# A change to a kernel

A Trainium2 kernel in raw Bass. Each change is traced through the code before it is run; then its result is given, and at the end why.

## The inputs

The reference program's inputs, by name, type and shape:

~~~text
x: float32 [6250, 48]
src: int32 [206250]
dst: int32 [206250]
edge_attr_40: float32 [206250, 40]
edge_weight: float32 [206250]
node_type_119: int32 [6250]
node_vec: float32 [6250]
L0_gnn_W1: float32 [48, 40]
L0_gnn_b1: float32 [48]
L0_gnn_W2: float32 [48, 48]
L0_gnn_b2: float32 [48]
L0_gnn_emb: float32 [119, 32]
L0_gnn_adaptW: float32 [32, 32]
L0_gnn_gamma: float32 [48]
L0_gnn_beta: float32 [48]
~~~

## The kernel

This version passes the check below. Parts that the changes do not touch are left out, as marked.

~~~python
import math
from contextlib import ExitStack
import concourse.bass as bass
from concourse import mybir
N, H, R, NEL, GE = 6250, 48, 40, 119, 32
E = 206250
P = 128
NB = -(-N // P)
T = 8
G = -(-E // (P * T))
EP = G * P * T
C = G * T
TBL = H + 1 + NEL
REC = H + 2
MW = H + 1
# ... lines 16 to 33 stand in the diff
    ctx = ExitStack()
    with ctx:
        def sb(name, shape, dt):
            return ctx.enter_context(nc.sbuf_tensor(name, shape, dt))
        def sem(name):
            return ctx.enter_context(nc.semaphore(name))
        bank4 = ctx.enter_context(nc.psum_tensor("banks0_3", [P, 4 * 512], f32))
        bank = [bank4[:, 512 * i:512 * (i + 1)] for i in range(4)] +\
# ... lines 42 to 51 stand in the diff
        tb = big1[:, :].bitcast(bf16).rearrange("p (b k c) -> p b k c", k=3, c=TBL)
        iota_f = sb("iota_f", [P, P], f32)
        iota_b = sb("iota_b", [P, P], bf16)
        iota_p = sb("iota_p", [P, 1], f32)
        ident_f = sb("ident_f", [P, P], f32)
        ident_b = sb("ident_b", [P, P], bf16)
        before_b = sb("before_b", [P, P], bf16)
        ones_b = sb("ones_b", [P, P], bf16)
        ones_f = sb("ones_f", [P, P], f32)
        row_i = sb("row_i", [P, 1], i32)
        row_a = sb("row_a", [P, 2], i32)
# ... lines 63 to 69 stand in the diff
        embt_s = sb("embt_s", [GE, NEL], f32)
        adwt_s = sb("adwt_s", [GE, GE], f32)
        pt_s = sb("pt_s", [GE, NEL], f32)
        at_s = sb("at_s", [NEL, NEL], f32)
        z_i = sb("z_i", [P, NB], i32)
        z_b = sb("z_b", [P, NB], bf16)
        z_f = sb("z_f", [P, NB], f32)
        at_r = sb("at_r", [NEL, NEL], f32)
        at3 = sb("at3", [NEL, 3, NEL], bf16)
        low_g = sb("low_g", [GP, GB], f32)
        high_g = sb("high_g", [GP, GB], f32)
# ... lines 81 to 87 stand in the diff
        digits = sb("digits", [NA * J, NBL], f32)
        base = sb("base", [P, NB + 1], f32)
        half_pi = sb("half_pi", [P, 1], f32)
        base_i = sb("base_i", [P, NB + 1], i32)
        first_c = sb("first_c", [P, NB], f32)
        last_c = sb("last_c", [P, NB], f32)
        tmp_i = sb("tmp_i", [P, NB], i32)
# ... lines 95 to 115 left out
        z_edge = sb("z_edge", [P, T], i32)
        zs = sb("zs", [P, T], f32)
        adapt = sb("adapt", [P, T], f32)
        junk = sb("junk", [P, T, NEL], f32)
        wm = sb("wm", [P, T], f32)
        gate_s = sb("gate_s", [P, T, H], f32)
# ... lines 122 to 143 stand in the diff
        sums = big1[:, 0:(NB + 1) * MW].rearrange("p (b c) -> p b c", c=MW)
        xn = big1[:, 2560:2560 + NB * H].rearrange("p (b c) -> p b c", c=H)
# ... lines 146 to 157 stand in the diff
            var_ready std_ready y_ready out_done""".split()
        s = {n: sem(n) for n in names}
# ... lines 160 to 165 stand in the diff
        block = ctx.enter_context(nc.Block())
        def over_last(ap, n):
            return ap.unsqueeze(ap.ndim).to_broadcast(list(ap.shape) + [n])
        def over_mid(ap, n):
# ... lines 170 to 203 stand in the diff
                    sp.dma_start(win_t[u][:, 0, :], table[bass.ds(low, P), :]).then_inc(win_in[u], 16)
                else:
                    if not first:
# ... lines 207 to 215 stand in the diff
                    group(0, u, True, low)
                with sp.Fori(1, HALF) as i:
                    for u, low in enumerate(lows(i)):
                        group(i, u, False, low)
            with sp.Else():
# ... lines 221 to 225 left out
            sp.wait_ge(s["table_out"], 16)
            sp.dma_start(xn, x.rearrange("(b p) c -> p b c", p=P)).then_inc(s["xn_in"], 16)
            sp.wait_ge(s["items_ready"], 1)
            for u in range(2):
                sp.wait_ge(rec_out[u], 16 * T * HALF)
# ... lines 231 to 233 left out
            def chunk(i, u, first, c):
                j = S3 * i + u
                if not first:
                    sp.wait_ge(s["part_psum"], j - S3 + 1)
                sp.dma_start(rec3[u][:, :, :],
                             sorted_rec[bass.ds(c * (P * K3), P * K3), :]
                             .rearrange("(p t) c -> p t c", t=K3)).then_inc(rec3_in[u], 16)
# ... lines 241 to 245 left out
            sp.wait_ge(s["y_ready"], 1)
            full = N // P
            sp.dma_start(out[0:full * P, :].rearrange("(b p) c -> p b c", p=P),
                         y2[:, 0:full, :]).then_inc(s["out_done"], 16)
            sp.dma_start(out[full * P:N, :], y2[0:N - full * P, full, :]).then_inc(s["out_done"], 16)
            sp.wait_ge(s["out_done"], 32)
        @block.gpsimd
        def _(pool):
            step = [0]
            def link(ins):
                step[0] += 1
                ins.then_inc(s["pool_step"], 1)
                pool.wait_ge(s["pool_step"], step[0])
            def iota(t, pattern, cm):
                link(pool.iota(t, pattern, base=0, channel_multiplier=cm, allow_small_or_imprecise_dtypes=True))
            iota(iota_f[:, :], [[1, P]], 0)
            iota(iota_b[:, :], [[1, P]], 0)
            iota(iota_p[:, :], [[0, 1]], 1)
# ... lines 264 to 269 stand in the diff
            link(pool.memset(half_pi[:, :], math.pi / 2))
            link(pool.memset(ident_f[:, :], 0.0))
            link(pool.memset(ident_b[:, :], 0.0))
            link(pool.memset(before_b[:, :], 1.0))
            for m in (ident_f, ident_b):
                link(pool.affine_select(out=m[:, :], in_=m[:, :], compare_op=ALU.not_equal, fill=1.0,
                                        base=0, pattern=[[-1, P]], channel_multiplier=1))
            link(pool.affine_select(out=before_b[:, :], in_=before_b[:, :], compare_op=ALU.is_gt, fill=0.0,
                                    base=0, pattern=[[1, P]], channel_multiplier=-1))
            pool.memset(w1bd[:, :], 0.0).then_inc(s["consts_ready"], 1)
            pool.memset(w2bd[:, :], 0.0).then_inc(s["consts_ready"], 1)
# ... lines 281 to 287 stand in the diff
            link(pool.tensor_tensor(xm_r, xm, part[0], ALU.subtract))
            link(pool.tensor_copy(part[1], xm_r))
            link(pool.tensor_tensor(xm_r, xm_r, part[1], ALU.subtract))
            pool.tensor_copy(part[2], xm_r).then_inc(s["split_ready"], 1)
            def gather(i, u):
                pool.wait_ge(idx_in[u], 16 * i + 16)
                pool.sem_inc(s["pool_turn"], 1)
# ... lines 295 to 298 left out
            def scatter(i, u):
                g = 2 * i + u
                pool.wait_ge(s["rec_ready"], g + 1)
                pool.wait_ge(s["side_ready"], g + 1)
                pool.wait_ge(s["pos_ready"], g + 1)
                pool.sem_inc(s["pool_turn"], 1)
# ... lines 305 to 311 stand in the diff
                with pool.Fori(0, HALF) as i:
                    scatter(i, 0)
# ... lines 314 to 324 left out
            pool.memset(big1[:, 0:(NB + 1) * MW], 0.0).then_inc(s["sums_zero"], 1)
# ... lines 326 to 330 left out
            def add_item(i, u, first, b):
# ... lines 332 to 335 left out
                pool.sem_inc(s["pool_turn"], 1)
                dest = big1[:, bass.ds(b * MW, MW)]
                pool.tensor_tensor(dest, dest, part3[u % 2][:, :], ALU.add).then_inc(s["part_added"], 1)
# ... lines 339 to 344 left out
        def _(act):
            act.wait_ge(s["consts_ready"], 2)
            for u in range(2):
                act.dma_start(w1bd[u * R:(u + 1) * R, u * H:(u + 1) * H], w1t).then_inc(s["consts_in"], 16)
                act.dma_start(w2bd[u * H:(u + 1) * H, u * H:(u + 1) * H], w2t).then_inc(s["consts_in"], 16)
                act.dma_start(b1c[u * H:(u + 1) * H, :], b1).then_inc(s["consts_in"], 16)
                act.dma_start(w2bd[2 * H:2 * H + 1, u * H:(u + 1) * H], b2).then_inc(s["consts_in"], 16)
            act.dma_start(embt_s[:, :], embt).then_inc(s["consts_in"], 16)
            act.dma_start(adwt_s[:, :], adaptwt).then_inc(s["consts_in"], 16)
            act.dma_start(gam[:, :], gamma.partition_broadcast(P)).then_inc(s["gb_in"], 16)
            act.dma_start(bet[:, :], beta.partition_broadcast(P)).then_inc(s["gb_in"], 16)
            act.wait_ge(s["pt_psum"], 1)
            act.activation(pt_s[:, :], bank[1][0:GE, 0:NEL], ACT.Copy).then_inc(s["pt_ready"], 1)
            act.wait_ge(s["at_psum"], 1)
            act.activation(at_s[:, :], bank[1][0:NEL, 128:128 + NEL], ACT.Copy).then_inc(s["at_ready"], 1)
            act.wait_ge(s["dist_clip"], 1)
# ... lines 361 to 367 stand in the diff
                    act.activation(tb[:, bass.ds(i * ZB + k, 1), :, MW:TBL].rearrange("p b k c -> p (b k) c"),
                                   bank[1 + k][:, 0:3 * NEL].rearrange("p (k c) -> p k c", k=3),
                                   ACT.Copy).then_inc(s["rows_ready"], 1)
# ... lines 371 to 388 stand in the diff
                act.activation(hid_s[0:2 * H, :], mlp_bank[0:2 * H, :], ACT.Silu,
                               bias=b1c[:, :]).then_inc(s["hid_ready"], 1)
                if again:
                    act.wait_ge(rec_out[u], P * i)
                act.activation(rec_t[u][:, :, H + 1], src_f[:, bass.ds(g * T, T)], ACT.Copy)\
# ... lines 394 to 400 left out
            def item(i, u, first):
# ... lines 402 to 405 left out
                act.activation(part3[u][:, :], bank[u][:, 0:MW], ACT.Copy).then_inc(s["part_ready"], 1)
# ... lines 407 to 415 left out
        def _(dve):
            step = [0]
            def link(ins):
                step[0] += 1
# ... lines 420 to 442 stand in the diff
            link(nc.vector.tensor_copy(row_af[:, :], row_a[:, :]))
            link(nc.vector.tensor_scalar(under_f[:, :, :], under_f[:, :, :], row_af[:, 0:1], None, ALU.is_gt))
            link(nc.vector.tensor_scalar(same_j[:, :], iota_f[:, 0:J], row_af[:, 1:2], None, ALU.is_equal))
            dve.wait_ge(s["dstg_in"], 16)
            link(nc.vector.tensor_reduce(low_g[:, :], dst_g, AX.X, ALU.min))
            link(nc.vector.tensor_reduce(high_g[:, :], dst_g, AX.X, ALU.max))
            link(nc.vector.tensor_scalar(low_g[:, :], low_g[:, :], float((NB - 1) * P), None, ALU.min))
            link(nc.vector.tensor_tensor(high_g[:, :], high_g[:, :], low_g[:, :], ALU.subtract))
            link(nc.vector.tensor_scalar(fits[:, :], high_g[:, :], float(P), None, ALU.is_lt))
            nc.vector.tensor_tensor(low_dg[:, :, :], over_last(low_g[:, :], GP), over_mid(ident_f[0:GP, 0:GP], GB),
# ... lines 453 to 462 stand in the diff
            dve.wait_ge(s["at_ready"], 1)
            link(nc.vector.tensor_copy(at3[:, 0, :], at_s[:, :]))
            link(nc.vector.tensor_tensor(at_r[:, :], at_s[:, :], at3[:, 0, :], ALU.subtract))
            link(nc.vector.tensor_copy(at3[:, 1, :], at_r[:, :]))
            link(nc.vector.tensor_tensor(at_r[:, :], at_r[:, :], at3[:, 1, :], ALU.subtract))
            nc.vector.tensor_copy(at3[:, 2, :], at_r[:, :]).then_inc(s["at3_ready"], 1)
            dve.wait_ge(s["zrow_in"], 16)
            dve.wait_ge(s["z_in"], 32)
            nc.vector.tensor_scalar(z_b[:, :], z_i[:, :], float(-ZBIAS), float(1 << ZSHIFT), ALU.add, ALU.mult)\
                .then_inc(s["zb_ready"], 1)
            def types(i, first):
                if not first:
                    dve.wait_ge(s["rows_psum"], ZB * i)
                nc.vector.tensor_scalar(zoh[:, :], zrow_i[:, bass.ds(i * (ZB * P), ZB * P)], iota_p[0:NEL, :],
                                        None, ALU.is_equal).then_inc(s["zoh_ready"], 1)
            types(0, True)
# ... lines 479 to 505 stand in the diff
            link(nc.vector.tensor_scalar(last_c[:, :], last_c[:, :], 1.0, None, ALU.add))
            link(nc.vector.tensor_tensor_scan(ends[:, :], ones_f[:, 0:NB], last_c[:, :], 0.0, ALU.mult, ALU.add))
            link(nc.vector.tensor_tensor(tmp_f[:, :], last_c[:, :], ends[:, :], ALU.subtract))
            link(nc.vector.tensor_tensor(first_c[:, :], first_c[:, :], tmp_f[:, :], ALU.add))
            link(nc.vector.memset(shift[:, :], 0.0))
            link(nc.vector.tensor_tensor(shift[:, 0:NB - 1], first_c[:, 1:NB], first_c[:, 0:NB - 1], ALU.subtract))
# ... lines 512 to 516 left out
            link(nc.vector.tensor_tensor(item_v[:, 1, :], item_v[:, 1, :], item_no[:, :], ALU.add))
            link(nc.vector.tensor_scalar(item_v[:, 1, :], item_v[:, 1, :], float(CH - 1), None, ALU.min))
            for w in range(2):
                nc.vector.tensor_tensor(item_dg[:, w], over_last(item_v[0:IP, w, :], IP),
                                        over_mid(ident_f[0:IP, 0:IP], IB), ALU.mult).then_inc(s["items_diag"], 1)
            dve.wait_ge(s["item_psum"], 2)
# ... lines 523 to 542 stand in the diff
                nc.vector.tensor_tensor(picked[:, :, :], place_bank, oh_hi[:, :, :], ALU.mult)\
                    .then_inc(s["place_picked"], 1)
                nc.vector.tensor_tensor(base[:, 0:NB], base[:, 0:NB], count_bank, ALU.add)\
                    .then_inc(s["base_moved"], 1)
                dve.wait_ge(s["place_picked"], g + 1)
                nc.vector.reduce_sum(place_f[:, :], picked[:, :, :], axis=AX.X).then_inc(s["place_f_ready"], 1)
                dve.wait_ge(s["place_f_ready"], g + 1)
                nc.vector.tensor_copy(place_i[:, :], place_f[:, :]).then_inc(s["place_i_ready"], 1)
                dve.wait_ge(s["place_i_ready"], g + 1)
                nc.vector.tensor_scalar(z_edge[:, :], place_i[:, :], ZSHIFT, None, ALU.arith_shift_right)\
                    .then_inc(s["z_ready"], 1)
                if again:
                    dve.wait_ge(rec_out[u], P * i)
                nc.vector.tensor_scalar(pos_t[u][:, :].bitcast(i32), place_i[:, :], (1 << ZSHIFT) - 1, None,
                                        ALU.bitwise_and).then_inc(s["pos_ready"], 1)
                dve.wait_ge(s["z_ready"], g + 1)
                nc.vector.tensor_scalar(zs[:, :], z_edge[:, :], float(ZBIAS), None, ALU.add)\
                    .then_inc(s["zs_ready"], 1)
            def two(ap):
                return ap.rearrange("p (k t) c -> p k t c", t=2)
            def message(g, i, u, again):
                dve.wait_ge(s["win_psum"], g + 1)
                dve.wait_ge(s["zs_ready"], g + 1)
                for t in range(T):
                    nc.vector.scalar_tensor_tensor(junk[:, t, :], iota_f[:, 0:NEL], zs[:, t:t + 1],
                                                   win_bank[:, t // 2, t % 2, MW:TBL], ALU.is_equal, ALU.mult,
                                                   accum_out=adapt[:, t:t + 1]).then_inc(s["adapt_ready"], 1)
                if again:
                    dve.wait_ge(rec_out[u], P * i)
                nc.vector.tensor_copy(two(rec_t[u][:, :, H:MW]), win_bank[:, :, :, H:MW]).then_inc(s["wm_ready"], 1)
# ... lines 573 to 575 left out
                dve.wait_ge(s["gate_psum"], g + 1)
                dve.wait_ge(s["adapt_ready"], T * g + T)
                nc.vector.tensor_tensor(gate_s[:, :, :], gate_bank, over_last(adapt[:, :], H), ALU.add)\
                    .then_inc(s["gate_ready"], 1)
                dve.wait_ge(s["wm_ready"], 2 * g + 2)
                nc.vector.tensor_tensor(two(wh_s[:, :, :]), win_bank[:, :, :, 0:H],
                                        two(over_last(wm[:, :], H)), ALU.mult).then_inc(s["wh_ready"], 1)
                dve.wait_ge(s["gate_ready"], g + 1)
# ... lines 584 to 605 stand in the diff
            def item(i, u, first):
                j = S3 * i + u
                v = u % 2
                dve.wait_ge(rec3_in[u], 16 * i + 16)
                if not first or u >= 2:
                    dve.wait_ge(s["part_psum"], j - 1)
                nc.vector.tensor_scalar(rel3[v][:, :], rec3[u][:, :, H + 1], item_low[:, bass.ds(j, 1)], None,
                                        ALU.subtract).then_inc(s["rel_ready"], 1)
                dve.wait_ge(s["rel_ready"], j + 1)
                nc.vector.tensor_tensor(oh3[v][:, :, :], over_mid(iota_f[:, :], K3), over_last(rel3[v][:, :], P),
                                        ALU.is_equal).then_inc(s["oh3_ready"], 1)
# ... lines 617 to 644 left out
            nc.vector.tensor_tensor(y2, y1, over_last(stat[0][:, :], H), ALU.mult).then_inc(s["y_ready"], 1)
        @block.tensor
        def _(pe):
            pe.wait_ge(s["consts_in"], 16 * 10)
            nc.tensor.matmul(bank[1][0:GE, 0:NEL], adwt_s[:, :], embt_s[:, :], start=True, stop=True)\
                .then_inc(s["pt_psum"], 1)
# ... lines 651 to 661 stand in the diff
            pe.wait_ge(s["digits_ready"], 1)
            for b in range(NBL):
                last = nc.tensor.matmul(bank[0][:, 256:256 + NB + 1],
                                        digits[:, b:b + 1].to_broadcast([NA * J, P]), under_f[0:NA * J, b, :],
                                        start=b == 0, stop=b == NBL - 1)
            last.then_inc(s["base_psum"], 1)
            pe.wait_ge(s["low_ready"], 1)
            pe.wait_ge(s["zb_ready"], 1)
            nc.tensor.matmul(bank[0][:, 0:GB], ones_f[0:GP, :], fits[:, :], start=True, stop=True)
            nc.tensor.matmul(bank[0][:, 64:64 + G], ones_f[0:GP, :], low_dg[:, :, :], start=True, stop=True)\
                .then_inc(s["low_psum"], 1)
            pe.wait_ge(s["at3_ready"], 1)
            def types(i, first):
                pe.wait_ge(s["zoh_ready"], i + 1)
                for k in range(ZB):
                    if not first:
# ... lines 678 to 685 left out
            for w in range(2):
                pe.wait_ge(s["items_diag"], w + 1)
                nc.tensor.matmul(bank[6 + w][:, 0:ITEMS], ones_f[0:IP, :],
# ... lines 689 to 704 stand in the diff
                for k in range(T // 2):
                    last = nc.tensor.transpose(mlp_bank[0:2 * R, k * P:(k + 1) * P],
                                               ea_t[u][:, 2 * R * k:2 * R * (k + 1)], ident_f[:, :])
                last.then_inc(s["eat_psum"], 1)
                pe.wait_ge(s["hi_ready"], g + 1)
                if prev:
                    pe.wait_ge(s["base_moved"], g)
                nc.tensor.matmul(place_bank, ident_f[:, :], over_mid(base[:, 0:NB], T), start=True, stop=False,
                                 skip_group_check=True)
                nc.tensor.matmul(place_bank, before_b[:, :], oh_hi[:, :, :], start=False, stop=False,
                                 skip_group_check=True)
                for t in range(T - 1):
# ... lines 717 to 738 stand in the diff
                    pe.wait_ge(rows_in[u], P * i + P)
                if prev:
# ... lines 741 to 747 stand in the diff
                pe.wait_ge(s["hid_ready"], g + 1)
                if prev:
                    pe.wait_ge(s["gate_ready"], g)
                for k in range(T // 2):
                    last = nc.tensor.matmul(gate_psum[:, 2 * H * k:2 * H * (k + 1)], hid_s[:, k * P:(k + 1) * P],
                                            w2bd[:, :], start=True, stop=True)
                last.then_inc(s["gate_psum"], 1)
# ... lines 755 to 765 left out
            def item(i, u, first):
# ... lines 767 to 771 left out
                for t in range(K3):
                    last = nc.tensor.matmul(bank[v][:, 0:MW], oh3[v][:, t, :], rec3[u][:, t, 0:MW],
                                            start=t == 0, stop=t == K3 - 1)
                last.then_inc(s["part_psum"], 1)
# ... lines 776 to 780 left out
def kernel(x, src, dst, edge_attr_40, edge_weight, node_type_119, node_vec, L0_gnn_W1, L0_gnn_b1,
# ... lines 782 to 786 left out
    pad = EP - E
    npad = NB * P - N
    def edges(a, fill):
        a = np.concatenate([np.asarray(a), np.full((pad,), fill, a.dtype)])
        return np.ascontiguousarray(a.reshape(G, P, T).transpose(1, 0, 2).reshape(P, C))
    def nodes(a):
        return np.ascontiguousarray(np.concatenate([np.asarray(a), np.zeros((npad,), a.dtype)]))
# ... lines 794 to 800 stand in the diff
        "in_z_nodes": np.ascontiguousarray(nodes(node_type_119).reshape(NB, P).T),
        "in_z_row": nodes(node_type_119),
        "in_mult": np.ascontiguousarray(nodes(node_vec).reshape(NB, P).T),
        "in_w1t": np.ascontiguousarray(np.asarray(L0_gnn_W1).T),
        "in_b1": np.asarray(L0_gnn_b1).reshape(H, 1),
        "in_w2t": np.ascontiguousarray(np.asarray(L0_gnn_W2).T),
# ... lines 807 to 812 left out
    args = []
    for name, a in arrays.items():
        dt = mybir.dt.from_np(a.dtype)
        if name == "in_dst":
            dt = mybir.dt.uint32
# ... lines 818 to 823 stand in the diff
    return run(nc, [arrays], core_ids=[0]).results[0]["out"]
~~~

## The check

Each version is built for the chip and then run in the instruction-level simulator with its race detector on. The run must end, and the outputs must be finite and agree with the reference within bounds. A version can fail by a data race, a semaphore race, a deadlock, NaN or inf, wrong values, a read of memory that it has not written, or a refusal by the build. The simulator fills memory that was never written with NaN and refuses most reads of bytes that still belong to an earlier tile.

## Change 1, to the kernel above

~~~diff
--- before.py
+++ after.py
@@ -16,18 +16,19 @@
 NA, NBL = 7, 8
 J = 16
 ZB = 7
-K3 = 4
+K3 = 8
 CH = EP // (P * K3)
+CSHIFT = (P * K3).bit_length() - 1
 IB = 4
-IP = -(-(CH + NB + 1) // (IB * 2)) * 2
+IP = -(-(CH + NB) // IB)
 GB, GP = 2, G // 2
 ZSHIFT, ZBIAS = 18, 64
 ITEMS = IB * IP
-S3 = 8
+S3 = 6
 CUTOFF = 6.0
 EPS = 1e-5
-def build(nc, x, src, dst, dst_rows, weight, ea, z_nodes, z_row, mult_nodes,
-          w1t, b1, w2t, b2, embt, adaptwt, gamma, beta, table, sorted_rec, out):
+def build(nc, x, src, src_rows, dst_rows, weight, ea, z_nodes, z_row, mult_nodes,
+          w1t, b1, w2t, b2, embt, adaptwt, gamma, beta, table, node_rows, sorted_rec, out):
     f32, bf16 = mybir.dt.float32, mybir.dt.bfloat16
     i32, u32 = mybir.dt.int32, mybir.dt.uint32
     ALU, ACT, AX = mybir.AluOpType, mybir.ActivationFunctionType, mybir.AxisListType
@@ -42,10 +43,10 @@
             [ctx.enter_context(nc.psum_tensor(f"bank{i}", [P, 512], f32)) for i in range(4, 8)]
         src_i = sb("src_i", [P, C], i32)
         hi_i = sb("hi_i", [P, C], i32)
-        lo_i = sb("lo_i", [P, C], i32)
         src_f = sb("src_f", [P, C], f32)
-        dst_i = sb("dst_i", [P, C], i32)
-        loc = sb("loc", [P, C], f32)
+        dist = sb("dist", [P, C], f32)
+        rows_b = sb("rows_b", [GP, GB, 2, P * T], bf16)
+        own_row = sb("own_row", [GP, P * T], f32)
         cutw = sb("cutw", [P, C], f32)
         big1 = sb("big1", [P, NB * 3 * TBL // 2], f32)
         big2 = sb("big2", [P, 6464], f32)
@@ -63,7 +64,7 @@
         row_af = sb("row_af", [P, 2], f32)
         under_f = sb("under_f", [P, NBL, NB + 1], f32)
         same_j = sb("same_j", [P, J], f32)
-        diag = sb("diag", [NA * J, J, NBL], f32)
+        diag = sb("diag", [NA * J, NBL, J], f32)
         w1bd = sb("w1bd", [2 * R, 2 * H], f32)
         w2bd = sb("w2bd", [2 * H + 1, 2 * H], f32)
         b1c = sb("b1c", [2 * H, 1], f32)
@@ -81,7 +82,6 @@
         fits = sb("fits", [GP, GB], f32)
         low_dg = sb("low_dg", [GP, GB, GP], f32)
         fit_all = sb("fit_all", [P, 2], f32)
-        low_all = sb("low_all", [P, G], f32)
         low_i = sb("low_i", [1, G], i32)
         windowed = sb("windowed", [1, 1], i32)
         mult_s = sb("mult_s", [P, NB], f32)
@@ -122,22 +122,25 @@
         wh_s = sb("wh_s", [P, T, H], f32)
         rec3 = [sb(f"rec3_{u}", [P, K3, REC], f32) for u in range(S3)]
         rel3 = [sb(f"rel3_{u}", [P, K3], f32) for u in range(2)]
-        oh3 = [sb(f"oh3_{u}", [P, K3, P], f32) for u in range(2)]
+        oh3_all = sb("oh3_all", [P, 2 * K3 * P], f32)
+        oh3 = [oh3_all[:, u * K3 * P:(u + 1) * K3 * P].rearrange("p (t c) -> p t c", c=P) for u in range(2)]
+        loc_g = oh3_all[0:GP, 0:GB * P * T].rearrange("p (b e) -> p b e", b=GB)
         part3 = [sb(f"part3_{u}", [P, MW], f32) for u in range(2)]
         gam = sb("gam", [P, H], f32)
         bet = sb("bet", [P, H], f32)
         stat = [sb(f"stat{i}", [P, NB], f32) for i in range(2)]
         oh_a = big1[:, 0:C * NA // 2].bitcast(bf16).rearrange("p (g a j) -> p g a j", a=NA, j=J)
-        oh_b = big2[:, 0:C * NBL // 2].bitcast(bf16).rearrange("p (g j b) -> p g j b", b=NBL, j=J)
+        oh_b = big2[:, 0:C * NBL // 2].bitcast(bf16).rearrange("p (b c) -> p b c", b=NBL)
+        dig_a, dig_b = (cutw[:, o:o + C // 2].bitcast(bf16) for o in (0, C // 2))
         work = sb("work", [P, NB * P], f32)
         zrow_i = work[0:NEL, :].bitcast(i32)
         WW, WO = T * 3 * TBL // 2, T * P // 2
         win_t = [work[:, u * WW:(u + 1) * WW].bitcast(bf16).rearrange("p (t c) -> p t c", t=T) for u in range(2)]
-        oh_lo, oh_loc, lot_s, loct_s = (work[:, 2 * WW + u * WO:2 * WW + (u + 1) * WO].bitcast(bf16)
-                                        for u in range(4))
-        oh_lo, oh_loc = (a.rearrange("p (t c) -> p t c", t=T) for a in (oh_lo, oh_loc))
-        dist = loc
-        dst_g = big1[0:GP, 8192:8192 + GB * P * T].bitcast(i32).rearrange("p (b e) -> p b e", b=GB)
+        oht = [work[:, 2 * WW + 2 * u * WO:2 * WW + 2 * (u + 1) * WO].bitcast(bf16)
+               .rearrange("p (k e) -> p k e", k=2) for u in range(2)]
+        dst_g, src_g = (big1[0:GP, 8192 + o:8192 + o + GB * P * T].bitcast(i32)
+                        .rearrange("p (b e) -> p b e", b=GB) for o in (0, GB * P * T))
+        row_t = [a[:, 0:P * T].bitcast(bf16) for a in (src_i, dist)]
         zoh = sb("zoh", [NEL, ZB * P], bf16)
         xm = big2[:, 0:NB * MW].rearrange("p (b c) -> p b c", c=MW)
         xm_r = big2[:, 2560:2560 + NB * MW].rearrange("p (b c) -> p b c", c=MW)
@@ -146,12 +149,12 @@
         y1 = big1[:, 4992:4992 + NB * H].rearrange("p (b c) -> p b c", c=H)
         y2 = big2[:, 0:NB * H].rearrange("p (b c) -> p b c", c=H)
         sq = big2[:, 2560:2560 + NB * H].rearrange("p (b c) -> p b c", c=H)
-        names = """src_in dist_in consts_in z_in zrow_in x_in dst_in dstg_in table_out
+        names = """src_in dist_in consts_in z_in zrow_in x_in dstg_in srcg_in table_out row_table_out rows_b_ready
             pool_turn pool_step consts_ready dve_step hist_in hist_ready digits_ready base_psum
             pt_psum pt_ready at_psum at_ready at3_ready zoh_ready rows_psum rows_ready xm_ready split_step split_ready
             zb_ready dist_clip cos_ready cut_half cutw_ready hilo_ready low_ready low_psum windows_ready
-            hi_ready lo_ready loc_ready place_psum place_picked place_f_ready place_i_ready pos_ready
-            z_ready zs_ready base_moved lot_psum lot_ready loct_psum loct_ready eat_psum eat_ready
+            hi_ready oht_ready place_psum place_picked place_f_ready place_i_ready pos_ready
+            z_ready zs_ready base_moved eat_psum eat_ready
             hid_psum hid_ready gate_psum gate_ready win_psum win_read adapt_ready wm_ready wh_ready
             rec_ready side_ready items_diag item_psum items_ready
             rel_ready oh3_ready part_psum part_ready part_added sums_zero xn_in gb_in
@@ -160,6 +163,7 @@
         ea_in = [sem(f"ea_in{u}") for u in range(2)]
         idx_in = [sem(f"idx_in{u}") for u in range(2)]
         win_in = [sem(f"win_in{u}") for u in range(2)]
+        row_in = [sem(f"row_in{u}") for u in range(2)]
         rows_in = [sem(f"rows_in{u}") for u in range(2)]
         rec_out = [sem(f"rec_out{u}") for u in range(2)]
         rec3_in = [sem(f"rec3_in{u}") for u in range(S3)]
@@ -170,34 +174,43 @@
             return ap.unsqueeze(1).to_broadcast([ap.shape[0], n] + list(ap.shape[1:]))
         win_bank = bank4[:, :].rearrange("p (k c) -> p k c", k=T // 2)[:, :, 0:2 * TBL]\
             .rearrange("p k (t c) -> p k t c", t=2)
-        mlp_bank, gate_psum, oht_psum, place_psum = bank[4], bank[5], bank[6], bank[7]
+        mlp_bank, gate_psum, place_psum = bank[4], bank[5], bank[7]
         gate_bank = gate_psum[:, 0:T * H].rearrange("p (t c) -> p t c", c=H)
-        oht_bank = oht_psum[:, :].bitcast(bf16)
         place_bank = place_psum[:, 0:T * NB].rearrange("p (t c) -> p t c", c=NB)
         count_bank = place_psum[:, T * NB:(T + 1) * NB]
         HALF = G // 2
         @block.sync
         def _(sp):
             sp.dma_start(src_i[:, :], src).then_inc(s["src_in"], 16)
-            sp.dma_start(dst_g, dst_rows.rearrange("(b g p) t -> g b (p t)", b=GB, p=P).bitcast(i32))\
+            sp.dma_start(dst_g, dst_rows.rearrange("(g b p) t -> g b (p t)", b=GB, p=P).bitcast(i32))\
                 .then_inc(s["dstg_in"], 16)
+            sp.dma_start(src_g, src_rows.rearrange("(g b p) t -> g b (p t)", b=GB, p=P))\
+                .then_inc(s["srcg_in"], 16)
             sp.dma_start(z_i[:, :], z_nodes).then_inc(s["z_in"], 16)
             sp.dma_start(mult_s[:, :], mult_nodes).then_inc(s["z_in"], 16)
             sp.dma_start(dist[:, :], weight).then_inc(s["dist_in"], 16)
             sp.dma_start(zrow_i, z_row.partition_broadcast(NEL)).then_inc(s["zrow_in"], 16)
-            sp.dma_start(dst_i[:, :], dst).then_inc(s["dst_in"], 16)
             sp.wait_ge(s["hist_ready"], 1)
             sp.dma_start(xm[:, :, 0:H], x.rearrange("(b p) c -> p b c", p=P)).then_inc(s["x_in"], 16)
+            sp.wait_ge(s["rows_b_ready"], GB)
+            sp.dma_start(node_rows.rearrange("(g b) e -> g (b e)", b=GB),
+                         rows_b[:, :, :, :].rearrange("g b k e -> g (b k e)")).then_inc(s["row_table_out"], 16)
             sp.wait_ge(s["rows_ready"], NB)
             sp.wait_ge(s["split_ready"], 1)
             sp.dma_start(table.rearrange("(b p) c -> p b c", p=P),
                          tb.rearrange("p b k c -> p b (k c)")).then_inc(s["table_out"], 16)
             sp.wait_ge(s["table_out"], 16)
+            sp.wait_ge(s["row_table_out"], 16)
+            sp.wait_ge(s["cutw_ready"], 1)
             def group(i, u, first, low):
                 g = 2 * i + u
                 if not first:
                     sp.wait_ge(s["eat_psum"], g - 1)
                 sp.dma_start(ea_t[u][:, :], ea[bass.ds(g * P, P), :]).then_inc(ea_in[u], 16)
+                if not first:
+                    sp.wait_ge(s["oht_ready"], g - 1)
+                sp.dma_start(row_t[u], node_rows[bass.ds(g, 1), :].rearrange("a e -> (a e)")
+                             .partition_broadcast(P)).then_inc(row_in[u], 16)
                 if low is not None:
                     if not first:
                         sp.wait_ge(s["win_psum"], g - 1)
@@ -207,9 +220,9 @@
                         sp.wait_ge(rows_in[u], P * i)
                     sp.dma_start(dst_t[u][:, :], dst_rows[bass.ds(g * P, P), :]).then_inc(idx_in[u], 16)
             def lows(i):
-                return [sp.value_load(low_i[0:1, bass.ds(2 * i + u, 1)], min_val=0, max_val=(NB - 1) * P)
+                return [sp.value_load(low_i[0:1, bass.ds(i + u * GP, 1)], min_val=0, max_val=(NB - 1) * P)
                         for u in range(2)]
-            sp.wait_ge(s["windows_ready"], 3)
+            sp.wait_ge(s["windows_ready"], 2)
             fast = sp.value_load(windowed[0:1, 0:1], min_val=0, max_val=1)
             with sp.If(fast > 0):
                 for u, low in enumerate(lows(0)):
@@ -264,6 +277,7 @@
             iota(row_i[:, :], [[0, 1]], 1)
             iota(under_f[:, :, :], [[-1, NBL], [1, NB + 1]], 0)
             iota(item_no[:, :], [[IP, IB]], 1)
+            iota(own_row[:, :], [[1, P], [0, T]], 0)
             link(pool.memset(ones_b[:, :], 1.0))
             link(pool.memset(ones_f[:, :], 1.0))
             link(pool.memset(hid_s[2 * H:2 * H + 1, :], 1.0))
@@ -281,7 +295,7 @@
             pool.wait_ge(s["x_in"], 16)
             pool.wait_ge(s["z_in"], 32)
             pool.wait_ge(s["digits_ready"], 1)
-            pool.wait_ge(s["low_ready"], 1)
+            pool.wait_ge(s["rows_b_ready"], GB)
             part = [tb[:, :, k, 0:MW] for k in range(3)]
             link(pool.tensor_copy(xm[:, :, H], mult_s[:, :]))
             link(pool.tensor_copy(part[0], xm))
@@ -305,7 +319,7 @@
                 for t in range(T):
                     pool.indirect_dma_start(sorted_rec, bass.IndirectOffsetOnAxis(ap=pos_t[u][:, t:t + 1], axis=0),
                                             rec_t[u][:, t, :], None).then_inc(rec_out[u], 16)
-            pool.wait_ge(s["windows_ready"], 3)
+            pool.wait_ge(s["windows_ready"], 2)
             pool.wait_ge(s["table_out"], 16)
             fast = pool.value_load(windowed[0:1, 0:1], min_val=0, max_val=1)
             with pool.If(fast > 0):
@@ -361,7 +375,7 @@
             act.activation(cutw[:, :], cutw[:, :], ACT.Sin, bias=half_pi[:, :],
                            scale=-math.pi / CUTOFF).then_inc(s["cos_ready"], 1)
             act.wait_ge(s["digits_ready"], 1)
-            act.wait_ge(s["low_ready"], 1)
+            act.wait_ge(s["rows_b_ready"], GB)
             with act.Fori(0, NB // ZB) as i:
                 for k in range(ZB):
                     act.wait_ge(s["rows_psum"], ZB * i + k + 1)
@@ -371,18 +385,10 @@
             def group(i, u, first):
                 g = 2 * i + u
                 prev, again = not first or u > 0, not first
-                act.wait_ge(s["lot_psum"], g + 1)
-                if prev:
-                    act.wait_ge(s["place_psum"], g)
-                act.activation(lot_s[:, :], oht_bank, ACT.Copy).then_inc(s["lot_ready"], 1)
                 act.wait_ge(s["eat_psum"], g + 1)
                 if prev:
                     act.wait_ge(s["hid_psum"], g)
                 act.activation(eat_s[:, :], mlp_bank[0:2 * R, :], ACT.Copy).then_inc(s["eat_ready"], 1)
-                act.wait_ge(s["loct_psum"], g + 1)
-                if prev:
-                    act.wait_ge(s["win_psum"], g)
-                act.activation(loct_s[:, :], oht_bank, ACT.Copy).then_inc(s["loct_ready"], 1)
                 act.wait_ge(s["hid_psum"], g + 1)
                 if prev:
                     act.wait_ge(s["gate_psum"], g)
@@ -420,23 +426,24 @@
                 ins.then_inc(s["dve_step"], 1)
                 dve.wait_ge(s["dve_step"], step[0])
             dve.wait_ge(s["src_in"], 16)
-            dig_a = src_f[:, :].bitcast(i32)
-            link(nc.vector.tensor_scalar(dig_a, src_i[:, :], 10, None, ALU.logical_shift_right))
+            link(nc.vector.tensor_scalar(hi_i[:, :], src_i[:, :], 10, None, ALU.logical_shift_right))
+            link(nc.vector.tensor_copy(dig_a, hi_i[:, :]))
             link(nc.vector.tensor_scalar(hi_i[:, :], src_i[:, :], 7, NBL - 1,
                                          ALU.logical_shift_right, ALU.bitwise_and))
-            dve.wait_ge(s["consts_ready"], 2)
-            link(nc.vector.tensor_tensor(
-                oh_a, dig_a.rearrange("p (g j) -> p g j", j=J).unsqueeze(2).to_broadcast([P, C // J, NA, J]),
-                over_last(iota_f[:, 0:NA], J).unsqueeze(1).to_broadcast([P, C // J, NA, J]), ALU.is_equal))
-            link(nc.vector.tensor_tensor(
-                oh_b.rearrange("p g j b -> p (g j) b"), over_last(hi_i[:, :], NBL),
-                over_mid(iota_f[:, 0:NBL], C), ALU.is_equal))
-            nc.vector.tensor_copy(adapt[:, 0:1], iota_f[:, 0:1]).then_inc(s["hist_in"], 1)
+            link(nc.vector.tensor_copy(dig_b, hi_i[:, :]))
+            for a in range(NA):
+                nc.vector.tensor_scalar(oh_a[:, :, a, :], dig_a.rearrange("p (g j) -> p g j", j=J), float(a), None,
+                                        ALU.is_equal)\
+                    .then_inc(s["hist_in"], 1)
+            for b in range(NBL):
+                nc.vector.tensor_scalar(oh_b[:, b, :], dig_b, float(b), None, ALU.is_equal)\
+                    .then_inc(s["hist_in"], 1)
+            dve.wait_ge(s["hist_in"], NA + NBL)
             link(nc.vector.tensor_scalar(hi_i[:, :], src_i[:, :], 7, None, ALU.logical_shift_right))
-            link(nc.vector.tensor_scalar(lo_i[:, :], src_i[:, :], P - 1, None, ALU.bitwise_and))
             nc.vector.tensor_copy(src_f[:, :], src_i[:, :]).then_inc(s["hilo_ready"], 1)
             dve.wait_ge(s["dist_in"], 16)
             nc.vector.tensor_scalar(cutw[:, :], dist[:, :], CUTOFF, None, ALU.min).then_inc(s["dist_clip"], 1)
+            dve.wait_ge(s["consts_ready"], 2)
             link(nc.vector.tensor_scalar(row_a[:, 0:1], row_i[:, :], 4, 3,
                                          ALU.logical_shift_right, ALU.logical_shift_left))
             link(nc.vector.tensor_scalar(row_a[:, 1:2], row_i[:, :], J - 1, None, ALU.bitwise_and))
@@ -453,10 +460,9 @@
                                     ALU.mult).then_inc(s["low_ready"], 1)
             dve.wait_ge(s["hist_ready"], 1)
             link(nc.vector.tensor_tensor(diag[:, :, :],
-                                         bank[0][0:NA * J, 0:J * NBL].rearrange("p (j b) -> p j b", b=NBL),
-                                         over_last(same_j[0:NA * J, :], NBL), ALU.mult))
-            link(nc.vector.reduce_sum(digits[:, :], diag[:, :, :].rearrange("p j b -> p b j"), axis=AX.X))
-            nc.vector.tensor_copy(adapt[:, 0:1], iota_f[:, 0:1]).then_inc(s["digits_ready"], 1)
+                                         bank[0][0:NA * J, 0:J * NBL].rearrange("p (b j) -> p b j", b=NBL),
+                                         over_mid(same_j[0:NA * J, :], NBL), ALU.mult))
+            nc.vector.reduce_sum(digits[:, :], diag[:, :, :], axis=AX.X).then_inc(s["digits_ready"], 1)
             dve.wait_ge(s["base_psum"], 1)
             link(nc.vector.tensor_copy(base[:, :], bank[0][:, 256:256 + NB + 1]))
             link(nc.vector.tensor_copy(base_i[:, :], base[:, :]))
@@ -479,27 +485,27 @@
             with dve.Fori(1, NB // ZB) as i:
                 types(i, False)
             dve.wait_ge(s["low_psum"], 1)
-            link(nc.vector.tensor_copy(low_all[:, :], bank[0][:, 64:64 + G]))
             link(nc.vector.reduce_sum(fit_all[:, 0:1], bank[0][:, 0:GB], axis=AX.X))
             link(nc.vector.tensor_scalar(fit_all[:, 1:2], fit_all[:, 0:1], G - 0.5, None, ALU.is_gt))
-            nc.vector.tensor_copy(low_i[:, :], low_all[0:1, :]).then_inc(s["windows_ready"], 1)
+            nc.vector.tensor_copy(low_i[:, :], bank[0][0:1, 64:64 + G]).then_inc(s["windows_ready"], 1)
             nc.vector.tensor_copy(windowed[:, :], fit_all[0:1, 1:2]).then_inc(s["windows_ready"], 1)
+            dve.wait_ge(s["srcg_in"], 16)
+            link(nc.vector.tensor_scalar(src_g, src_g, P - 1, None, ALU.bitwise_and))
+            link(nc.vector.tensor_copy(rows_b[:, :, 0, :], src_g))
+            for b in range(GB):
+                link(nc.vector.scalar_tensor_tensor(loc_g[:, b, :], dst_g[:, b, :], low_g[:, b:b + 1],
+                                                    own_row[:, :], ALU.subtract, ALU.subtract))
+                nc.vector.scalar_tensor_tensor(rows_b[:, b, 1, :], loc_g[:, b, :], fit_all[0:GP, 1:2],
+                                               own_row[:, :], ALU.mult, ALU.add).then_inc(s["rows_b_ready"], 1)
             dve.wait_ge(s["cos_ready"], 1)
             link(nc.vector.tensor_scalar(cutw[:, :], cutw[:, :], 1.0, 0.5, ALU.add, ALU.mult))
-            link(nc.vector.scalar_tensor_tensor(cutw[:, :], dist[:, :], CUTOFF, cutw[:, :],
-                                                ALU.is_lt, ALU.mult))
-            dve.wait_ge(s["dst_in"], 16)
-            link(nc.vector.tensor_tensor(loc[:, :].rearrange("p (g t) -> p g t", t=T),
-                                         dst_i[:, :].rearrange("p (g t) -> p g t", t=T),
-                                         over_last(low_all[:, :], T), ALU.subtract))
-            link(nc.vector.tensor_scalar(loc[:, :], loc[:, :], iota_p[:, :], fit_all[:, 1:2],
-                                         ALU.subtract, ALU.mult))
-            nc.vector.tensor_scalar(loc[:, :], loc[:, :], iota_p[:, :], None, ALU.add).then_inc(s["windows_ready"], 1)
-            link(nc.vector.tensor_scalar(tmp_i[:, :], base_i[:, 0:NB], 9, None, ALU.arith_shift_right))
+            nc.vector.scalar_tensor_tensor(cutw[:, :], dist[:, :], CUTOFF, cutw[:, :],
+                                           ALU.is_lt, ALU.mult).then_inc(s["cutw_ready"], 1)
+            link(nc.vector.tensor_scalar(tmp_i[:, :], base_i[:, 0:NB], CSHIFT, None, ALU.arith_shift_right))
             link(nc.vector.tensor_scalar(first_c[:, :], tmp_i[:, :], float(CH - 1), None, ALU.min))
             link(nc.vector.tensor_scalar(tmp_f[:, :], base[:, 1:NB + 1], -1.0, None, ALU.add))
             link(nc.vector.tensor_copy(tmp_i[:, :], tmp_f[:, :]))
-            link(nc.vector.tensor_scalar(tmp_i[:, :], tmp_i[:, :], 9, None, ALU.arith_shift_right))
+            link(nc.vector.tensor_scalar(tmp_i[:, :], tmp_i[:, :], CSHIFT, None, ALU.arith_shift_right))
             link(nc.vector.tensor_copy(tmp_f[:, :], tmp_i[:, :]))
             link(nc.vector.tensor_tensor(last_c[:, :], tmp_f[:, :], first_c[:, :], ALU.max))
             link(nc.vector.tensor_tensor(last_c[:, :], last_c[:, :], first_c[:, :], ALU.subtract))
@@ -523,20 +529,17 @@
             link(nc.vector.tensor_scalar(item_low[:, :], bank[6][:, 0:ITEMS], float(P), None, ALU.mult))
             nc.vector.tensor_copy(item_bkt[:, :], bank[6][0:1, 0:ITEMS]).then_inc(s["items_ready"], 1)
             nc.vector.tensor_copy(item_chk[:, :], bank[7][0:1, 0:ITEMS]).then_inc(s["items_ready"], 1)
-            dve.wait_ge(s["windows_ready"], 3)
-            def one_hots(g, prev):
-                if prev:
-                    dve.wait_ge(s["lot_psum"], g)
-                nc.vector.tensor_tensor(oh_lo[:, :, :], over_last(lo_i[:, bass.ds(g * T, T)], P),
-                                        over_mid(iota_f[:, :], T), ALU.is_equal).then_inc(s["lo_ready"], 1)
+            dve.wait_ge(s["cutw_ready"], 1)
+            def one_hots(g, i, u, prev, again):
                 if prev:
                     dve.wait_ge(s["place_psum"], g)
                 nc.vector.tensor_tensor(oh_hi[:, :, :], over_last(hi_i[:, bass.ds(g * T, T)], NB),
                                         over_mid(iota_f[:, 0:NB], T), ALU.is_equal).then_inc(s["hi_ready"], 1)
-                if prev:
-                    dve.wait_ge(s["loct_psum"], g)
-                nc.vector.tensor_tensor(oh_loc[:, :, :], over_last(loc[:, bass.ds(g * T, T)], P),
-                                        over_mid(iota_f[:, :], T), ALU.is_equal).then_inc(s["loc_ready"], 1)
+                dve.wait_ge(row_in[u], 16 * i + 16)
+                if again:
+                    dve.wait_ge(s["win_psum"], g - 1)
+                nc.vector.tensor_scalar(oht[u].rearrange("p k e -> p (k e)"), row_t[u], iota_p[:, :], None,
+                                        ALU.is_equal).then_inc(s["oht_ready"], 1)
             def places(g, i, u, again):
                 dve.wait_ge(s["hi_ready"], g + 1)
                 dve.wait_ge(s["place_psum"], g + 1)
@@ -584,22 +587,22 @@
                 dve.wait_ge(s["wh_ready"], g + 1)
                 nc.vector.tensor_tensor(rec_t[u][:, :, 0:H], gate_s[:, :, :], wh_s[:, :, :], ALU.mult)\
                     .then_inc(s["rec_ready"], 1)
-            one_hots(0, False)
+            one_hots(0, 0, 0, False, False)
             places(0, 0, 0, False)
-            one_hots(1, True)
+            one_hots(1, 0, 1, True, False)
             message(0, 0, 0, False)
             places(1, 0, 1, False)
-            one_hots(2, True)
+            one_hots(2, 1, 0, True, True)
             message(1, 0, 1, False)
             places(2, 1, 0, True)
             with dve.Fori(1, HALF - 1) as i:
-                one_hots(2 * i + 1, True)
+                one_hots(2 * i + 1, i, 1, True, True)
                 message(2 * i, i, 0, True)
                 places(2 * i + 1, i, 1, True)
-                one_hots(2 * i + 2, True)
+                one_hots(2 * i + 2, i + 1, 0, True, True)
                 message(2 * i + 1, i, 1, True)
                 places(2 * i + 2, i + 1, 0, True)
-            one_hots(G - 1, True)
+            one_hots(G - 1, HALF - 1, 1, True, True)
             message(G - 2, HALF - 1, 0, True)
             places(G - 1, HALF - 1, 1, True)
             message(G - 1, HALF - 1, 1, True)
@@ -651,11 +654,11 @@
             pe.wait_ge(s["pt_ready"], 1)
             nc.tensor.matmul(bank[1][0:NEL, 128:128 + NEL], pt_s[:, :], embt_s[:, :], start=True, stop=True)\
                 .then_inc(s["at_psum"], 1)
-            pe.wait_ge(s["hist_in"], 1)
+            pe.wait_ge(s["hist_in"], NA + NBL)
             hist = bank[0][0:NA * J, 0:J * NBL]
             def count(c, start, stop):
-                return nc.tensor.matmul(hist, oh_a[:, c, :, :].rearrange("p a j -> p (a j)"),
-                                        oh_b[:, c, :, :].rearrange("p j b -> p (j b)"), start=start, stop=stop)
+                return nc.tensor.matmul(hist, oh_a[:, c].rearrange("p a j -> p (a j)"), oh_b[:, :, c * J:(c + 1) * J],
+                                        start=start, stop=stop)
             for c in range(C // J):
                 last = count(c, c == 0, c == C // J - 1)
             last.then_inc(s["hist_ready"], 1)
@@ -689,16 +692,10 @@
                                  item_dg[:, w].rearrange("p b c -> p (b c)"), start=True, stop=True)\
                     .then_inc(s["item_psum"], 1)
             pe.wait_ge(s["items_ready"], 2)
-            pe.wait_ge(s["windows_ready"], 3)
+            pe.wait_ge(s["windows_ready"], 2)
             def group(i, u, first, windowed):
                 g = 2 * i + u
                 prev = not first or u > 0
-                pe.wait_ge(s["lo_ready"], g + 1)
-                if prev:
-                    pe.wait_ge(s["loct_ready"], g)
-                for t in range(T):
-                    last = nc.tensor.transpose(oht_bank[:, t * P:(t + 1) * P], oh_lo[:, t, :], ident_b[:, :])
-                last.then_inc(s["lot_psum"], 1)
                 pe.wait_ge(ea_in[u], 16 * i + 16)
                 if prev:
                     pe.wait_ge(s["hid_ready"], g)
@@ -717,22 +714,17 @@
                     nc.tensor.matmul(place_bank[:, t + 1:T, :], ones_b[:, :],
                                      over_mid(oh_hi[:, t, :], T - 1 - t), start=False, stop=False,
                                      skip_group_check=True)
-                pe.wait_ge(s["lot_ready"], g + 1)
+                pe.wait_ge(s["oht_ready"], g + 1)
                 for t in range(T):
-                    nc.tensor.matmul(place_bank[:, t, :], lot_s[:, t * P:(t + 1) * P], z_b[:, :],
+                    nc.tensor.matmul(place_bank[:, t, :], oht[u][:, 0, t::T], z_b[:, :],
                                      start=False, stop=True, skip_group_check=True)
                 for t in range(T):
                     last = nc.tensor.matmul(count_bank, ones_b[:, :], oh_hi[:, t, :],
                                             start=t == 0, stop=t == T - 1)
                 last.then_inc(s["place_psum"], 1)
-                pe.wait_ge(s["loc_ready"], g + 1)
-                for t in range(T):
-                    last = nc.tensor.transpose(oht_bank[:, t * P:(t + 1) * P], oh_loc[:, t, :], ident_b[:, :])
-                last.then_inc(s["loct_psum"], 1)
                 pe.wait_ge(s["eat_ready"], g + 1)
                 nc.tensor.matmul(mlp_bank[0:2 * H, :], w1bd[:, :], eat_s[:, :], start=True, stop=True)\
                     .then_inc(s["hid_psum"], 1)
-                pe.wait_ge(s["loct_ready"], g + 1)
                 if windowed:
                     pe.wait_ge(win_in[u], 16 * i + 16)
                 else:
@@ -741,7 +733,7 @@
                     pe.wait_ge(s["wh_ready"], g)
                 for t in range(T):
                     for k in range(3):
-                        last = nc.tensor.matmul(win_bank[:, t // 2, t % 2, :], loct_s[:, t * P:(t + 1) * P],
+                        last = nc.tensor.matmul(win_bank[:, t // 2, t % 2, :], oht[u][:, 1, t::T],
                                                 win_t[u][:, 0 if windowed else t, k * TBL:(k + 1) * TBL],
                                                 start=k == 0, stop=k == 2)
                 last.then_inc(s["win_psum"], 1)
@@ -794,7 +786,7 @@
     arrays = {
         "in_x": np.concatenate([np.asarray(x), np.zeros((npad, H), np.float32)]),
         "in_src": edges(src, NB * P - 1),
-        "in_dst_edges": edges(dst, N - 1),
+        "in_src_rows": np.concatenate([np.asarray(src), np.full((pad,), NB * P - 1, np.int32)]).reshape(G * P, T),
         "in_dst": np.concatenate([np.asarray(dst), np.full((pad,), N - 1, np.int32)]).reshape(G * P, T),
         "in_weight": edges(edge_weight, 0),
         "in_ea": np.concatenate([np.asarray(edge_attr_40), np.zeros((pad, R), np.float32)]).reshape(G * P, T * R),
@@ -818,6 +810,7 @@
             arrays[name] = a.view(np.uint32)
         args.append(nc.dram_tensor(name, a.shape, dt, kind="ExternalInput").ap())
     args.append(nc.dram_tensor("node_table", (NB * P, 3 * TBL), mybir.dt.bfloat16, kind="Internal").ap())
+    args.append(nc.dram_tensor("node_rows", (G, 2 * P * T), mybir.dt.bfloat16, kind="Internal").ap())
     args.append(nc.dram_tensor("sorted_rec", (EP, REC), mybir.dt.float32, kind="Internal").ap())
     args.append(nc.dram_tensor("out", (N, H), mybir.dt.float32, kind="ExternalOutput").ap())
     build(nc, *args)
~~~

### Trace

1. The hunks in order.
 - Constants: `K3` 4 to 8, `CSHIFT` new, `IP`, `S3` 8 to 6; `build` gains `src_rows` and `node_rows` and loses `dst`.
 - Buffers: `lo_i`, `dst_i`, `loc`, `low_all` go. `dist`, `rows_b`, `own_row`, `oh3_all` come. `diag` is reordered. `loc_g` lies in `oh3_all`, `dig_a`/`dig_b` in `cutw`, `src_g` in `big1`, `row_t` in `src_i`/`dist`, `oht` in `work`.
 - Semaphores: `srcg_in`, `row_table_out`, `rows_b_ready`, `oht_ready`, `row_in` come in; `cutw_ready`, already declared, comes into use. The lo/loc/lot/loct names and `dst_in` go. `windows_ready` ends at 2.
 - Sync: loads `src_g`, stores `node_rows`, broadcasts a row per group, `lows` uses `i + u * GP`.
 - Pool: an iota for `own_row`; the wait on `low_ready` becomes `rows_b_ready` >= `GB`.
 - Act: the same wait change before the row loop; two evacuations per group go.
 - Vector: new histogram one-hots, `rows_b` computed after the `types` loop, new `one_hots`.
 - Tensor: histogram operands, transposes removed, strided stationary reads of `oht`.
 - Host: `in_src_rows` and the `node_rows` DRAM tensor.

2. Constants. G = 202, C = 1616, GP = 101. `CH` = 206848 / 1024 = 202 and `CSHIFT` = 10, which matches 1024 records per chunk. `IP` = ceil(251 / 4) = 63 and `ITEMS` = 252 = 6 * 42. With S3 even, `v = u % 2` still equals j % 2. At most CH + NB - 1 = 250 items are needed when every bucket spans its chunks. This closes.

3. Space. Added: rows_b 8192, own_row 4096, rec3 3200, oh3 4096, rel3 32. Removed: two C-wide buffers 12928, low_all 808, plus the smaller item buffers. Growth is below 6 KiB and the total cannot be formed with lines 95 to 115 left out. Skipped.

4. Histogram. `dig_a` is 808 fp32 columns of `cutw` as 1616 bf16, and `dig_b` is the other half. The 7 + 8 compares each raise `hist_in`, and `dve.wait_ge(s["hist_in"], NA + NBL)` precedes the write of `cutw` by the min. The moving operand `oh_b[:, :, c * J:(c + 1) * J]` has 8 * 16 = 128 columns in (b j) order, and `diag` reads (b j). Immediates replace `iota_f`, so moving the `consts_ready` wait down leaves no unwritten read: `row_i` and `iota_f` are read after it. Closes.

5. Is `src_g` in bounds, and safe under `tb`? It runs from 10240 to 12288 of `big1`, which has 49 * 252 = 12348 columns, clear of `oh_a` (0 to 5656). `tb` covers all of `big1`, so Pool and Act must not write it until Vector has finished `dst_g` and `src_g`. Both reads are linked before the last `rows_b_ready`, so `wait_ge(rows_b_ready, GB)` does protect them. Whether those waits can be met is the next question.

6. Can Act get past `act.wait_ge(s["rows_b_ready"], GB)`? It stands before `with act.Fori(0, NB // ZB)`, whose copies out of `bank[1 + k]` raise `rows_ready`. In Vector's program the increments of `rows_b_ready` come after `types(0, True)`, after `with dve.Fori(1, NB // ZB) as i: types(i, False)`, and after `dve.wait_ge(s["low_psum"], 1)`. So Vector must finish types 0 to 6 first (49 / 7 = 7 trips).
 - `types(0)`: no wait; `zoh_ready` = 1. Tensor produces rows 0 to 6 into banks 1 to 7 and `rows_psum` reaches 7. Act has read none of them.
 - `types(1)`: `dve.wait_ge(s["rows_psum"], 7)` is met; `zoh_ready` = 2.
 - Tensor, trip 1, k = 0: the output bank is `bank[1]` again, still unread. The line after `if not first:` is left out, but Act's `rows_ready` is the printed signal that a bank has been emptied.
 - `types(2)`: `dve.wait_ge(s["rows_psum"], 14)`. It needs trip 1 of Tensor.
 - Act: `digits_ready` is met, and `rows_b_ready` is 0 of 2.

7. The cycle: Vector at `types(2)` waits for Tensor's row 14; Tensor in trip 1 waits for Act to empty bank 1; Act waits for `rows_b_ready`, which Vector raises only after `types(6)`. No later instruction of any engine can break it, since each queue is stopped at its own wait. The earlier wait, on `low_ready`, did not have this fault: that increment is on `low_dg`, before the `types` loop. Tensor overwriting the unread bank with no wait would lose rows, which makes the unseen wait needed. Pool's and Sync's waits are behind the same block and add nothing.

8. Could the build refuse first? `oht[u][:, 1, t::T]` is a bf16 stationary operand with a free step of 8, and its partitions come from dim 0. `oht` fits `work`: 4032 + 2048 = 6080 of 6272 columns. `loc_g` needs 2048 of the 2048 columns of `oh3_all`. `own_row` takes 128 * 8 = 1024 values. `scalar_tensor_tensor` takes [101, 1] fp32 scalars at partition 0. No refusal appears.

9. Values in the remaining places. `dst_g` is now "(g b p)", so partition q, block b is group 2q + b; the low matmul puts it at b * 101 + q, and `lows` reads i + u * 101 for g = 2i + u. These agree. `row_t[u]` holds 2048 bf16 per partition, equal to one `node_rows` row; reuse waits on `oht_ready` >= g - 1, which covers the last use of slot u at g - 2. `oht[u]` reuse waits on `win_psum` >= g - 1, and the place matmuls precede it on Tensor.

10. Aliasing of `row_t`. `dist` is last read by the op raising `cutw_ready`, which Sync awaits. `src_i` is last read by the `src_f` copy, earlier on Vector's FIFO queue. The loads into `row_t` lie past the blocked point and cannot be met first.

11. Weighing. The cycle of steps 6 and 7 is met on every schedule, before any group runs, and depends on one left-out wait whose purpose the printed bank reuse fixes; without that wait a bank race would take its place. Nothing earlier was found. The forecast is that all queues stop with Act at `rows_b_ready`, Vector at `rows_psum` 14 and Tensor in its second trip: a deadlock.

Verdict before the run: it deadlocks (chance of passing: 3 in 100).

### Result

The version deadlocked.

~~~text
DeadlockException: Deadlock detected!
simulate(): machine quiescent with 13 timeline(s) still parked — deadlock:
  Core 0: DVE waits for PE, PE waits for ACT, ACT waits for DVE.
  The program has branches, so an instruction said to be still to come may never run.
  Core 0: DVE is stuck at I-3014 (FusedRegOps, just before kernel.py:482): rows_psum (Sem125) is 7 and must be >= 14. PE I-2138 (Matmult, kernel.py:682) would add 1, but PE is stuck at it; 6 more instructions would add to it.
  Core 0: PE is stuck at I-2138 (Matmult, kernel.py:682): rows_ready (Sem126) is 0 and must be >= 1. ACT I-1209 (Activation, kernel.py:382) would add 1, but comes 4 instructions after I-1192, where ACT is stuck; 6 mo
~~~

## Trying a fix

Steps 6 and 7 found this cycle. `rows_psum` 7 of 14 holds DVE at `types(2)`, and `rows_ready` 0 of 1 holds PE; the printed text is cut before ACT's own wait. `rows_b_ready` must be raised before the DVE `types` loop, so only that loop moves.

~~~diff
--- before.py
+++ after.py
@@ -483,6 +483,4 @@
                                         None, ALU.is_equal).then_inc(s["zoh_ready"], 1)
             types(0, True)
-            with dve.Fori(1, NB // ZB) as i:
-                types(i, False)
             dve.wait_ge(s["low_psum"], 1)
             link(nc.vector.reduce_sum(fit_all[:, 0:1], bank[0][:, 0:GB], axis=AX.X))
@@ -498,4 +496,6 @@
                 nc.vector.scalar_tensor_tensor(rows_b[:, b, 1, :], loc_g[:, b, :], fit_all[0:GP, 1:2],
                                                own_row[:, :], ALU.mult, ALU.add).then_inc(s["rows_b_ready"], 1)
+            with dve.Fori(1, NB // ZB) as i:
+                types(i, False)
             dve.wait_ge(s["cos_ready"], 1)
             link(nc.vector.tensor_scalar(cutw[:, :], cutw[:, :], 1.0, 0.5, ALU.add, ALU.mult))
~~~

`low_psum` needs only `low_ready` and `zb_ready`, both raised before `types(0, True)`, and the row matmuls use banks 1 to 7 while Vector reads bank 0. So both `rows_b_ready` counts arrive and Act can drain the banks. No buffer or count changes. The remaining risk is a fault in the group loops, which have not yet run: the `row_t` aliases or the strided `oht` operands. Steps 9 and 10 support both, so a pass is likely. Chance of passing: 85 in 100.

The patched version passed the check.

The pass confirms that `rows_b_ready` now arrives in time; the patched version was not run on a chip. It cures the fault. `zoh_ready` from trip 1 on now waits behind the `rows_b` block. Needed was only that both increments come before `types(2)`, so "must be raised before" the loop is too strict. "`low_psum` needs only" omits earlier Tensor waits such as `digits_ready`. The strided `oht` operands are in step 8. That the row matmuls write banks 1 to 7 stands in left-out lines and is inferred from Act's reads of `bank[1 + k]`.

## Why change 1 failed

The deciding rule, from the code and the message, is that a wait is unmeetable if its increment lies behind a wait that needs what the waiter does only after its own wait; here that second wait is in the `types` loop. Before the change Act waited at that place on `low_ready`, raised by `low_dg` above `types`, so the same bank cycle could turn. A chip would hang too, since the waits are in the program itself; not run.

The trace in hindsight. Steps 6 and 7 decided it and hold. They rested on a left-out Tensor wait, inferred from reuse of `bank[1]` and Act's printed `rows_ready`; the message confirms it as the wait at I-2138, and adds the count of `rows_ready`, which the trace did not write out. The result also shows that the build did not refuse first, the doubt of step 8. What steps 9 and 10 say of the groups lay past the blocked point. The patched version leaves those lines alone and passed, so no second fault showed there, though no run tested one of those hunks alone.

To carry over. When a wait before a consumer loop is moved to a later semaphore, find where the producer raises it and check that no wait before that point, in a loop or outside one, needs what the consumer does only after its own wait, directly or through another engine. When the increment is then put ahead of the loop, check the waits of the engines feeding it in the same way.
